# A change to a kernel

A Trainium2 kernel in raw Bass. Each change is traced through the code before it is run; then its result is given, and at the end why.

## The inputs

The reference program's inputs, by name, type and shape:

~~~text
L0_attn_x: float32 [4, 1024, 128]
L0_attn_W1: float32 [128, 256]
L0_attn_b1: float32 [256]
L0_attn_W2: float32 [128, 256]
L0_attn_b2: float32 [256]
L0_attn_conv_w: float32 [256, 4]
L0_attn_conv_b: float32 [256]
L0_attn_A_log: float32 [256, 16]
L0_attn_x_proj_w: float32 [256, 96]
L0_attn_dt_proj_w: float32 [64, 256]
L0_attn_dt_proj_b: float32 [256]
L0_attn_D_skip: float32 [256]
L0_attn_Wo: float32 [256, 128]
L0_attn_bo: float32 [128]
L0_ffn_router_w: float32 [8, 128]
L0_ffn_gate_w: float32 [8, 352, 128]
L0_ffn_up_w: float32 [8, 352, 128]
L0_ffn_down_w: float32 [8, 128, 352]
L0_c: float32 [4, 128]
L0_wmod: float32 [128, 768]
~~~

## The kernel

This version passes the check below. Parts that the changes do not touch are left out, as marked.

~~~python
from contextlib import ExitStack
import concourse.bass as bass
from concourse import mybir
fp32 = mybir.dt.float32
int32 = mybir.dt.int32
ALU = mybir.AluOpType
ACT = mybir.ActivationFunctionType
AX = mybir.AxisListType
ds = bass.ds
P = 128
BATCH, SEQ, HID = 4, 1024, 128
MLP, NSTATE, DTRANK, CONVK = 256, 16, 64, 4
EXPERTS, INTER, TOPK = 8, 352, 2
NTOK = BATCH * SEQ
HALVES = MLP // P
BANK = 512
CH = SEQ // P
SEG = SEQ // BANK
SEGS = NTOK // BANK
CS = BANK // P
STEPS = SEGS * NSTATE
# ... lines 22 to 24 left out
RING, S_SLOTS, DBU_BANKS, DA_SLOTS, C_GROUP, LAG = 6, 3, 3, 6, 4, 3
INNER = [(c * P, min(P, INTER - c * P)) for c in range(-(-INTER // P))]
NIN = len(INNER)
XS_SLOTS = 4
SHARED = BATCH - 1
def tiles_for(rows):
    return rows * TOPK * SEQ // P + EXPERTS - 1
SHARED_TILES, LAST_TILES = -(-tiles_for(SHARED) // XS_SLOTS) * XS_SLOTS, tiles_for(1)
TILES = SHARED_TILES + LAST_TILES
# ... lines 34 to 39 stand in the diff
        eng.wait_ge(signal, count)
def pool_chunks(k):
    s = k // NSTATE
    return 1 + k % 2 if s < 2 else k % 2 if s == SEGS - 1 else 1
def act_scaled(k):
    return sum(CS - pool_chunks(j) for j in range(k + 1))
def pool_scaled(k):
    return sum(pool_chunks(j) > 0 for j in range(k + 1))
# ... lines 48 to 53 stand in the diff
            return ctx.enter_context(nc.sbuf_tensor(name, shape, dt))
        def sem(name):
            return ctx.enter_context(nc.semaphore(name))
        xT = sb("xT", [P, NTOK])
        ident = sb("ident", [P, P])
# ... lines 59 to 65 stand in the diff
        w2 = sb("w2", [P, MLP])
        wo = sb("wo", [P, HALVES, HID])
        xproj = sb("xproj", [P, HALVES, PROJ])
        dtw = sb("dtw", [DTRANK, MLP])
# ... lines 70 to 80 left out
        cT = sb("cT", [P, BATCH])
        siluc = sb("siluc", [P, BATCH])
        mod = sb("mod", [P, 6, BATCH])
        modt = sb("modt", [P, 2, BATCH])
        gabo = sb("gabo", [P, BATCH])
        gahalf = sb("gahalf", [P, BATCH])
# ... lines 87 to 97 stand in the diff
        sq = [sb(f"sq{k}", [P, BANK]) for k in range(2)]
        hT = [sb(f"hT{k}", [P, HALO + BANK]) for k in range(2)]
        small = sb("small", [P, 2, 3, CS])
        u = sb("u", [P, 2, HALVES, BANK])
        gate = sb("gate", [P, 3, HALVES, BANK])
# ... lines 103 to 108 left out
        delta = sb("delta", [P, 2, HALVES, BANK])
        S = sb("S", [P, S_SLOTS, CS, MLP])
        dA = sb("dA", [P, DA_SLOTS, BANK])
        Cb = sb("Cb", [P, 2, C_GROUP, BANK])
        ring = sb("ring", [P, RING, HALVES, BANK])
# ... lines 114 to 120 stand in the diff
        stat = sb("stat", [P, 3, CS])
        prob = sb("prob", [P, SW])
        ahead = sb("ahead", [P, SW * EXPERTS])
        chosen = sb("chosen", [P, TOPK, RW])
        both = sb("both", [P, RW + RW + EXPERTS])
        ntile = sb("ntile", [P, EXPERTS])
        firsts = sb("firsts", [P, EXPERTS])
        starts = sb("starts", [P, EXPERTS])
        ends = sb("ends", [P, EXPERTS])
# ... lines 130 to 141 stand in the diff
        expert = sb("expert", [P, TILES], int32)
        ring_all = ring[:, :, :, :].rearrange("p r a t -> p (r a t)")
        wmod = ring_all[:, 0:6 * P].rearrange("p (k m) -> p k m", k=6)
        w1 = ring_all[:, 2 * BANK:2 * BANK + MLP]
        convb = ring_all[:, 4 * BANK:4 * BANK + MLP * CONVK]
        down_w = soft[:, :, :, :].rearrange("p k a t -> p (k a t)").rearrange("p (c m) -> p c m", c=NIN)
        experts_w = gateup_w[:, 0:EXPERTS * 2 * INTER].rearrange("p (e k i) -> p e k i", e=EXPERTS, k=2)
        GATH_SLOTS = 16
        gath = ring_all[:, 0:GATH_SLOTS * TOPK * HID].rearrange("p (q j h) -> p q j h", j=TOPK, h=HID)
        mix = ring_all[:, GATH_SLOTS * TOPK * HID:GATH_SLOTS * TOPK * HID + CH * HID].rearrange("p (c h) -> p c h", h=HID)
# ... lines 152 to 158 stand in the diff
        both_w = tiles_of(s_all, 4 * NIN * P, 2, INTER + NIN * P)
        psum = ctx.enter_context(nc.psum_tensor("psum", [P, 8 * BANK], fp32))
        def bank(i, n=1):
            return psum[:, i * BANK:(i + n) * BANK]
        PY = bank(0, 2)
        PYc = PY.rearrange("p (c m) -> p c m", c=CS)
        FB, FA, FT = bank(5), bank(6), bank(7)
# ... lines 166 to 168 left out
        PX, PM = bank(6)[:, 0:P], bank(7)
# ... lines 170 to 175 left out
        PIECES = ["fmean", "fvar", "frstd", "u0", "u1", "gate0", "gate1", "uT0", "uT1",
                  "xproj", "bt", "dt0", "dt1", "dT0", "dT1",
                  "yT0", "yT1", "wo", "tmean", "tvar", "trstd", "logit", "rows", "prefix"]
        filled = {n: sem(f"{n}_filled") for n in PIECES}
        read = {n: sem(f"{n}_read") for n in PIECES}
        loaded = {n: sem(f"load_{n}") for n in ("c", "attn", "gateup", "down")}
        loaded_x = [sem(f"loaded_x{b}") for b in range(BATCH)]
        zeroed = sem("zeroed")
        setup = sem("setup")
        siluc_ready, mod_filled, mod_step, a_exp, corr_ready, corr_filled, const_ready = (
            sem(n) for n in ("siluc_ready", "mod_filled", "mod_step", "a_exp", "corr_ready", "corr_filled", "const_ready"))
        sq_ready, lnv_ready, y0_ready, newton, halo_ready, h_ready = (
            [sem(f"{n}{k}") for k in range(2)] for n in ("sq_ready", "lnv_ready", "y0_ready", "newton", "halo_ready", "h_ready"))
        tanh_u, u_ready, gabo_added = sem("tanh_u"), sem("u_ready"), sem("gabo_added")
        av_ready, e_ready, lw_ready, w_ready, softplus_step, delta_ready = (
            sem(n) for n in ("av_ready", "e_ready", "lw_ready", "w_ready", "softplus_step", "delta_ready"))
        c_stored, c_loaded = sem("c_stored"), [sem(f"c_loaded{k}") for k in range(2)]
# ... lines 193 to 214 stand in the diff
        MOD_STEPS = 23
        CONSTS = 7
        PLACE_STEPS = 4
# ... lines 218 to 221 left out
        def writes(b):
            return 16 * b * TOPK * CS
# ... lines 224 to 228 left out
        SHARED_SEGS = SHARED * SEG
# ... lines 230 to 232 left out
        def tile_schedule(eng, tile, beside, combine):
            for t in range(MIX_STEP + BATCH * CH + 4):
# ... lines 235 to 237 left out
                if t < TILES + 2:
                    rnd = min(t // XS_SLOTS, (TILES - 1) // XS_SLOTS)
# ... lines 240 to 243 left out
        def _(sp):
            sp.dma_start(cT[:, :], cT_d).then_inc(loaded["c"], 16)
            sp.dma_start(wmod, wmod_d.rearrange("h (k m) -> h k m", k=6)).then_inc(loaded["c"], 16)
            sp.dma_start(bo[:, :], bo_d).then_inc(loaded["c"], 16)
            sp.dma_start(xT[:, 0:SEQ], xT_d[:, 0:SEQ]).then_inc(loaded_x[0], 16)
            sp.dma_start(w1, w1_d).then_inc(loaded["attn"], 16)
            sp.dma_start(convb, conv_d.rearrange("d k -> (d k)").partition_broadcast(P)).then_inc(loaded["attn"], 16)
            sp.dma_start(conv[:, :, :], conv_d.rearrange("(a p) m -> p a m", p=P)).then_inc(loaded["attn"], 16)
            sp.dma_start(cols[:, :, :], cols_d.rearrange("p (k a) -> p k a", k=5)).then_inc(loaded["attn"], 16)
            sp.dma_start(A[:, :, :], alog_d.rearrange("(a p) m -> p a m", p=P)).then_inc(loaded["attn"], 16)
            sp.dma_start(w2[:, :], w2_d).then_inc(loaded["attn"], 16)
            sp.dma_start(xproj[:, :, :], xproj_d.rearrange("(a p) m -> p a m", p=P)).then_inc(loaded["attn"], 16)
            sp.dma_start(dtw[:, :], dtw_d).then_inc(loaded["attn"], 16)
            sp.dma_start(wo[:, :, :], wo_d.rearrange("(a p) m -> p a m", p=P)).then_inc(loaded["attn"], 16)
            sp.dma_start(router[:, :], router_d).then_inc(loaded["attn"], 16)
            for b in range(1, BATCH):
                sp.dma_start(xT[:, b * SEQ:(b + 1) * SEQ], xT_d[:, b * SEQ:(b + 1) * SEQ]).then_inc(loaded_x[b], 16)
            def store_rows(f):
                sp.wait_ge(read["xproj"], f + 1)
                sp.dma_start(c_rows[f * NSTATE:(f + 1) * NSTATE, :], xp[DTRANK + NSTATE:PROJ, :]).then_inc(c_stored, 16)
            def load_rows(group_):
                first = group_ * C_GROUP
                sp.wait_ge(c_stored, 16 * (first // NSTATE + 1))
                wait(sp, prod_ready, first - C_GROUP)
                sp.dma_start(Cb[:, group_ % 2, :, :].rearrange("p n t -> p (n t)"),
                             c_rows[first:first + C_GROUP, :].rearrange("n t -> (n t)").partition_broadcast(P)
                             ).then_inc(c_loaded[group_ % 2], 16)
            store_rows(0)
# ... lines 272 to 284 stand in the diff
                clear(i)
            for s in range(SEGS):
                if s + 1 < SEGS:
# ... lines 288 to 295 left out
                if s == SEGS - 1:
                    sp.wait_ge(delta_ready, SEGS * HALVES)
# ... lines 298 to 306 left out
                            clear(early + (group_ - 2) * 3 + i)
            sp.wait_ge(read["dT1"], SEGS)
            sp.wait_ge(table_cleared, 16 * CLEARS)
# ... lines 310 to 351 stand in the diff
            nc.gpsimd.memset(ones[:, :], 1.0).then_inc(setup, 1)
# ... lines 353 to 360 stand in the diff
                                    pattern=[[1, P]], channel_multiplier=-1).then_inc(setup, 1)
            nc.gpsimd.affine_select(out=before[:, :, :], in_=before[:, :, :], compare_op=ALU.is_gt, fill=0.0, base=0,
                                    pattern=[[1, EXPERTS], [-1, EXPERTS]], channel_multiplier=0).then_inc(setup, 1)
            nc.gpsimd.affine_select(out=late[:, :], in_=late[:, :], compare_op=ALU.is_gt, fill=0.0, base=HALO,
# ... lines 365 to 376 stand in the diff
                if front is not None and gap == 17:
                    pool.wait_ge(read["fmean"], front + 1)
                    nc.gpsimd.tensor_scalar(xT[:, cut(front)], xT[:, cut(front)], gabo[:, front // SEG:front // SEG + 1], None,
                                            ALU.add).then_inc(gabo_added, 1)
# ... lines 381 to 386 stand in the diff
                s, n = divmod(k, NSTATE)
                own = pool_chunks(k)
                if own:
                    if n == 0:
                        pool.wait_ge(read["bt"], s + 1)
                        pool.wait_ge(read["dT1"], s + 1)
                    wait(pool, turned_in, HALVES * (k - S_SLOTS + 1))
# ... lines 394 to 396 left out
            pool.wait_ge(mod_step, MOD_STEPS)
# ... lines 398 to 402 left out
            for k in range(STEPS):
# ... lines 404 to 407 left out
                if s % SEG == 0:
                    nc.gpsimd.tensor_copy(state[:, n, :], ring[:, k % RING, :, BANK - 1]).then_inc(kept, 1)
                    pool.wait_ge(kept, s // SEG * NSTATE + n + 1)
                group_, own = divmod(k, C_GROUP)
                pool.wait_ge(c_loaded[group_ % 2], 16 * (group_ // 2 + 1))
                nc.gpsimd.tensor_tensor(ring[:, k % RING], ring[:, k % RING],
                                        Cb[:, group_ % 2, own, :].unsqueeze(1).to_broadcast([P, HALVES, BANK]),
# ... lines 415 to 443 stand in the diff
                return nc.tensor.matmul(out, lhsT, rhs, start=start, stop=stop)
            def turn(out, block_in, start=True):
                return nc.tensor.matmul(out, block_in, ident[0:block_in.shape[0], 0:block_in.shape[0]],
                                        is_transpose=True, start=start, stop=True, skip_group_check=True)
            last_read = {"FA": None, "FB": None, "FT": None}
# ... lines 449 to 561 left out
            def prefix(call):
# ... lines 563 to 565 left out
                def work(out):
                    product(out[:, 0:width], below[:, :], both[:, RW:RW + width], True, False)
                    for j in range(1, chunks + 1):
                        at = RW - j * EXPERTS
# ... lines 570 to 572 left out
            def gap_work(gap, window):
                front_, inner_, tail_ = places(gap, window)
                call = routed(window)
# ... lines 576 to 646 left out
            def gate_up(k, par):
                pe.wait_ge(xt_read, k + 1)
                pe.wait_ge(weights_copied, k + 1)
                wait(pe, silu_ready, k - 1)
# ... lines 651 to 653 left out
                wait(pe, inner_ready, k - 1)
                if k == 1:
                    pe.wait_ge(y_out, SEGS)
# ... lines 657 to 659 left out
            def down(k, par, e):
# ... lines 661 to 663 left out
                wait(pe, o_read, k - 1)
# ... lines 665 to 667 left out
                last.then_inc(o_filled, 1)
            def combine(m):
                h, rest = divmod(m, CH // SEG)
                if rest == 0 and 1 <= h <= BATCH * SEG:
                    h -= 1
                    wait(pe, mt_read, h)
                    pe.wait_ge(mixed, (h + 1) * (CH // SEG * TOPK))
# ... lines 675 to 677 left out
            def tile(k, par, rnd):
                if k == SHARED_TILES:
                    pe.wait_ge(table, 3)
                if k + 1 < TILES:
                    slot = (par + 1) % XS_SLOTS
# ... lines 683 to 695 stand in the diff
            def square(name, f, k):
                act.wait_ge(read[name], f + 1)
                nc.scalar.activation(sq[k][:, :], xc[k][:, :], ACT.Square).then_inc(sq_ready[k], 1)
# ... lines 699 to 704 left out
            def modulate(name, f, k):
                b = f // SEG
                act.wait_ge(read[name], f + 1)
                nc.scalar.activation(hT[k][:, HALO:HALO + BANK], xc[k][:, :], ACT.Identity, scale=mod[:, 3 * k + 1, b:b + 1],
                                     bias=mod[:, 3 * k, b:b + 1]).then_inc(h_ready[k], 1)
            def front(gap, f):
# ... lines 711 to 716 left out
                if gap == 25:
                    wait(act, filled["gate1"], f)
                    old = zeros[:, 0:HALO] if f % SEG == 0 else hT[0][:, BANK:HALO + BANK]
                    nc.scalar.copy(hT[0][:, 0:HALO], old).then_inc(halo_ready[0], 1)
                    act.wait_ge(halo_ready[0], f + 1)
                    modulate("frstd", f, 0)
                if gap in (30, 3):
                    a = int(gap == 3)
                    act.wait_ge(filled[f"u{a}"], f + 1)
                    nc.scalar.activation(u[:, f % 2, a, :], FA, ACT.Tanh, scale=0.5, bias=zhalf[:, a:a + 1]
                                         ).then_inc(read[f"u{a}"], 1)
                if gap == 4:
                    act.wait_ge(read["u1"], f + 1)
# ... lines 730 to 737 left out
            def project(gap, f):
# ... lines 739 to 746 left out
                if gap in (13, 15):
                    a = (gap - 13) // 2
                    act.wait_ge(filled[f"dt{a}"], f + 1)
                    wait(act, delta_ready, f * HALVES)
                    nc.scalar.activation(ev[:, a, :], FB, ACT.Abs, bias=cols[:, 3, a:a + 1]).then_inc(av_ready, 1)
                    nc.scalar.activation(rv[:, a, :], FB, ACT.Relu, bias=cols[:, 3, a:a + 1]).then_inc(read[f"dt{a}"], 1)
# ... lines 753 to 759 left out
                if gap in (18, 21):
                    a = (gap - 18) // 3
                    act.wait_ge(read["dt1"], f + 1)
                    wait(act, delta_ready, f * HALVES + a)
                    nc.scalar.activation(FB, ev[:, a, :], ACT.Identity, bias=1.0).then_inc(w_ready, 1)
            def tail(gap, f):
                if gap == 6:
                    act.wait_ge(summed, NSTATE * HALVES * (f + 1))
                    nc.scalar.copy(ysb[:, :, :].rearrange("p c m -> p (c m)"), PY).then_inc(y_out, 1)
# ... lines 769 to 775 left out
            def routing(gap, f):
                if gap == 0:
                    act.wait_ge(route, f * ROUTE_STEPS + 2)
                    nc.scalar.activation(FT[:, 2 * SW:3 * SW], FT[:, SW:2 * SW], ACT.Exp).then_inc(prob_exp, 1)
                if gap == 6:
# ... lines 781 to 787 stand in the diff
                    routing(gap, window - 2)
                if tail_ is not None:
                    tail(gap, tail_)
# ... lines 791 to 794 left out
            def scale_in(k):
                s, n = divmod(k, NSTATE)
                if n == 0:
                    act.wait_ge(read["bt"], s + 1)
                    act.wait_ge(read["dT1"], s + 1)
                wait(act, turned_in, HALVES * (k - S_SLOTS + 1))
# ... lines 801 to 803 left out
            def decay(k, a):
# ... lines 805 to 807 left out
                wait(act, scanned, k * HALVES + a - DA_SLOTS + 1)
                nc.scalar.activation(dA[:, (k * HALVES + a) % DA_SLOTS, :], delta[:, s % 2, a, :], ACT.Exp,
                                     scale=A[:, a, n:n + 1]).then_inc(da_ready, 1)
            act.wait_ge(loaded["c"], 48)
            nc.scalar.activation(siluc[:, :], cT[:, :], ACT.Silu).then_inc(siluc_ready, 1)
            act.wait_ge(loaded["attn"], 16 * ATTN_LOADS)
# ... lines 814 to 820 stand in the diff
            for k in (0, 1):
                scale_in(k)
                for a in range(HALVES):
                    decay(k, a)
            for k in range(STEPS):
# ... lines 826 to 837 left out
            act.wait_ge(turned_in, STEPS * HALVES)
            act.wait_ge(loaded["gateup"], 32)
            act.wait_ge(group, GROUP_STEPS)
            def copy_weights(k, par):
                if k == SHARED_TILES:
                    act.wait_ge(table, 3)
                wait(act, u_filled, k - 1)
                e = act.value_load(expert[0:1, ds(k, 1)], min_val=0, max_val=EXPERTS - 1)
                nc.scalar.copy(both_w[:, par % 2, :], gateup_w[:, ds(e * 2 * INTER, INTER + NIN * P)]).then_inc(weights_copied, 1)
            copy_weights(0, 0)
            def tile(k, par, rnd):
                if k + 1 < TILES:
                    copy_weights(k + 1, par + 1)
                if k < TILES:
                    act.wait_ge(g_filled, k + 1)
                    wait(act, inner_ready, k - 1)
                    nc.scalar.activation(silu[:, par % 2, :], PG(par)[:, 0:NIN * P], ACT.Silu).then_inc(silu_ready, 1)
            def combine(m):
                h, rest = divmod(m - 3, CH // SEG)
# ... lines 857 to 863 left out
        def _(dve):
# ... lines 865 to 950 left out
            def routing(gap, f):
# ... lines 952 to 973 left out
                if gap == 4:
                    at = g * SW if b == BATCH - 1 else 0
# ... lines 976 to 991 left out
            def tile_places(total, most, then):
                over = past[:, 0:EXPERTS * most].rearrange("p (e k) -> p e k", e=EXPERTS)
                shape = [P, EXPERTS, most]
# ... lines 995 to 1001 left out
            def positions(call):
# ... lines 1003 to 1006 left out
                cut_ = slice(g * CS, g * CS + chunks)
                s = [call * PLACE_STEPS]
                def then(ins):
                    ins.then_inc(place, 1)
                    s[0] = s[0] + 1
                    dve.wait_ge(place, s[0])
                total = FT[:, width:width + EXPERTS]
                slot = FT[:, 2 * RW:2 * RW + width]
                picked = FT[:, 4 * RW:4 * RW + TOPK * width].rearrange("p (j w) -> p j w", j=TOPK)
                found = FT[:, 6 * RW:6 * RW + TOPK * chunks].rearrange("p (j c) -> p j c", j=TOPK)
                dve.wait_ge(filled["prefix"], call + 1)
# ... lines 1018 to 1021 left out
                then(V.tensor_tensor(by_expert(slot), by_expert(FT[:, 0:width]),
                                     starts[:, :].unsqueeze(1).to_broadcast([P, chunks, EXPERTS]), ALU.add))
                if not last:
                    then(V.tensor_tensor(starts[:, :], starts[:, :], total, ALU.add))
                then(V.tensor_tensor(picked, chosen[:, :, 0:width], slot.unsqueeze(1).to_broadcast([P, TOPK, width]), ALU.mult))
# ... lines 1027 to 1038 stand in the diff
                V.tensor_tensor(pt, tile_f[:, 0:n].unsqueeze(2).to_broadcast(shape),
                                ends[:, :].unsqueeze(1).to_broadcast(shape), ALU.is_ge).then_inc(signal, 1)
                dve.wait_ge(signal, count + 1)
                V.reduce_sum(expert_f[:, 0:n], pt, AX.X).then_inc(signal, 1)
                dve.wait_ge(signal, count + 2)
                V.scalar_tensor_tensor(expert[:, first:first + n], expert_f[:, 0:n], float(EXPERTS - 1), zeros[:, 0:n],
# ... lines 1045 to 1051 stand in the diff
                    ins.then_inc(group, 1)
                    s[0] += 1
                    if more:
# ... lines 1055 to 1063 stand in the diff
                if gap == 10:
                    shape = [P, EXPERTS, SHARED * CH]
                    then(V.tensor_tensor(over, free[:, :].unsqueeze(2).to_broadcast(shape),
                                         tile_128[:, 0:SHARED * CH].unsqueeze(1).to_broadcast(shape), ALU.is_gt), True)
                    then(V.reduce_sum(ntile[:, :], over, AX.X))
# ... lines 1069 to 1076 left out
                if gap == 14:
                    shape = [P, SHARED_TILES, EXPERTS]
# ... lines 1079 to 1082 left out
                if gap == 16:
                    then(V.scalar_tensor_tensor(expert[:, 0:SHARED_TILES], expert_f[:, :], float(EXPERTS - 1),
                                                zeros[:, 0:SHARED_TILES], ALU.min, ALU.add))
                if gap == 17:
                    then(V.tensor_tensor(pt, pt, free[:, :].unsqueeze(1).to_broadcast([P, SHARED_TILES, EXPERTS]), ALU.mult))
                if gap == 18:
# ... lines 1089 to 1103 stand in the diff
                call = routed(window)
                if 0 <= window - 2 < SEGS:
# ... lines 1106 to 1112 stand in the diff
                if inner_ is not None:
                    project(gap, inner_)
                if front_ is not None:
                    front(gap, front_)
            def scan(k, a):
                s, n = divmod(k, NSTATE)
                if a == 0:
                    wait(dve, summed, HALVES * (k - RING + 1))
                    if s % SEG:
                        dve.wait_ge(kept, s // SEG * NSTATE + n + 1)
                dve.wait_ge(turned_in, k * HALVES + a + 1)
                dve.wait_ge(da_ready, k * HALVES + a + 1)
                V.tensor_tensor_scan(ring[:, k % RING, a, :], dA[:, (k * HALVES + a) % DA_SLOTS, :], db(k, a),
                                     state[:, n, a:a + 1] if s % SEG else 0.0, ALU.mult, ALU.add).then_inc(scanned, 1)
            V.memset(mean_w[:, :], 1.0 / HID).then_inc(mod_step, 1)
            V.memset(eps[:, :], LN_EPS).then_inc(mod_step, 1)
            V.memset(half[:, :], 0.5).then_inc(mod_step, 1)
            V.memset(both[:, :], 0.0).then_inc(mod_step, 1)
            V.memset(corr_in[:, :, :], 0.0).then_inc(mod_step, 1)
# ... lines 1132 to 1140 stand in the diff
            V.tensor_copy(mod[:, :, :], bank(4)[:, 0:6 * BATCH].rearrange("p (k b) -> p k b", k=6)).then_inc(mod_step, 1)
            dve.wait_ge(mod_step, 13)
            gates = mod[:, 2:6:3, :]
            V.tensor_scalar(modt[:, :, :], gates, -1.0, 0.25, ALU.mult, ALU.max).then_inc(mod_step, 1)
            dve.wait_ge(mod_step, 14)
            V.tensor_tensor(modt[:, :, :], modt[:, :, :], gates, ALU.max).then_inc(mod_step, 1)
            V.tensor_scalar(mod[:, 1:5:3, :], mod[:, 1:5:3, :], 1.0, None, ALU.add).then_inc(mod_step, 1)
            dve.wait_ge(mod_step, 16)
            V.tensor_scalar(gates, gates, 0.0, 2.0, ALU.is_ge, ALU.mult).then_inc(mod_step, 1)
            dve.wait_ge(mod_step, 17)
            V.scalar_tensor_tensor(gates, gates, -1.0, modt[:, :, :], ALU.add, ALU.mult).then_inc(mod_step, 1)
            dve.wait_ge(mod_step, 18)
            V.tensor_scalar(gabo[:, :], mod[:, 2, :], bo[:, 0:1], None, ALU.mult).then_inc(mod_step, 1)
            V.tensor_scalar(gahalf[:, :], mod[:, 2, :], 0.5, None, ALU.mult).then_inc(mod_step, 1)
            dve.wait_ge(loaded["attn"], 16 * ATTN_LOADS)
            for a in range(HALVES):
                V.tensor_scalar(Ddiag[:, a, :], ident[:, :], cols[:, 4, a:a + 1], None, ALU.mult).then_inc(mod_step, 1)
            V.tensor_scalar(b2half[:, :], cols[:, 1, :], 0.5, None, ALU.mult).then_inc(mod_step, 1)
            dve.wait_ge(mod_step, MOD_STEPS)
# ... lines 1160 to 1162 left out
            V.reduce_sum(zhalf[:, :], conv[:, :, :], AX.X).then_inc(const_ready, 1)
# ... lines 1164 to 1168 left out
            V.tensor_tensor(zhalf[:, :], zhalf[:, :], cols[:, 2, :], ALU.add).then_inc(const_ready, 1)
# ... lines 1170 to 1190 left out
            def turned(k, par):
                dve.wait_ge(xt_filled, k + 1)
                wait(dve, u_filled, k - 1)
                V.tensor_copy(xsT[:, par % 2, :], PX).then_inc(xt_read, 1)
            def tile(k, par, rnd):
                if k + 1 < TILES:
                    turned(k + 1, par + 1)
# ... lines 1198 to 1204 stand in the diff
                    dve.wait_ge(u_filled, k + 1)
                    wait(dve, o_filled, k - 1)
                    V.tensor_tensor(innerT[:, par % 2, :], silu[:, par % 2, :], PU(par)[:, 0:NIN * P], ALU.mult
                                    ).then_inc(inner_ready, 1)
            def combine(m):
                b, c = divmod(m, CH)
                if m == 0:
# ... lines 1212 to 1221 stand in the diff
                h, rest = divmod(m - 1, CH // SEG)
                if rest == 0 and 1 <= h <= BATCH * SEG:
                    h -= 1
                    cut = slice(h * BANK, (h + 1) * BANK)
# ... lines 1226 to 1230 left out
def kernel(**inputs):
# ... lines 1232 to 1236 left out
    at, ff = "L0_attn_", "L0_ffn_"
# ... lines 1238 to 1253 left out
    token_tables, result_tables = (
        [nc.dram_tensor(f"{name}{k}", (n, HID), mb.dt.float32, kind="Internal").ap() for k, n in enumerate(sizes)]
# ... lines 1256 to 1260 left out
~~~

## The check

Each version is built for the chip and then run in the instruction-level simulator with its race detector on. The run must end, and the outputs must be finite and agree with the reference within bounds. A version can fail by a data race, a semaphore race, a deadlock, NaN or inf, wrong values, a read of memory that it has not written, or a refusal by the build. The simulator fills memory that was never written with NaN and refuses most reads of bytes that still belong to an earlier tile. The race detector takes semaphore waits and drains, with what follows from them, as order. Queue order serves between TensorE's matmuls and transposes, except in the row-tile case below; on another engine it does not order a compute instruction's write after an earlier compute instruction's read, whatever the distance. It also counts as data races, when nothing orders them, two engines on one PSUM bank and 32-partition quadrant, reads included; two matmuls from different row tiles of one tiling mode into one bank and quadrant; and two Pool instructions in which different Q7 cores both read or both write the same 16 partitions, the cores being counted from each operand's start partition. A wait on an engine's compute instruction covers its earlier compute instructions. Most reads of SBUF or PSUM bytes last written under another tensor's name are refused, padding included.

## Change 1, to the kernel above

~~~diff
--- before.py
+++ after.py
@@ -34,6 +34,7 @@
 REGION = SHARED * SEQ + P
 SPARE_TILES = SHARED_TILES - SHARED * TOPK * SEQ // P
 MIX_STEP = SHARED_TILES + 6
+ROW = HID + 8
 TAIL_GAP, TAIL_TILES = 7, 17
 def wait(eng, signal, count):
     if not (isinstance(count, int) and count <= 0):
@@ -48,6 +49,9 @@
 def adaln_kernel(nc, xT_d, w1_d, w2_d, wo_d, xproj_d, dtw_d, alog_d, conv_d, cols_d, bo_d, router_d,
                  gate_d, up_d, down_d, cT_d, wmod_d, outT_d, xs_d, ys_d):
     c_rows = nc.dram_tensor("c_rows", (SEGS * NSTATE, BANK), fp32, kind="Internal").ap()
+    token_rows = [nc.dram_tensor(f"token_rows{k}", (n, ROW), fp32, kind="Internal").ap()
+                  for k, n in enumerate((EXPERTS * REGION + SPARE_TILES * P, LAST_TILES * P))]
+    results = nc.dram_tensor("results", (TOPK * NTOK + TILES * P, HID), fp32, kind="Internal").ap()
     ctx = ExitStack()
     with ctx:
         def sb(name, shape, dt=fp32):
@@ -59,7 +63,7 @@
         mean_w = sb("mean_w", [P, P])
         ones = sb("ones", [P, P])
         below = sb("below", [P, P])
-        zeros = sb("zeros", [P, HID])
+        zeros = sb("zeros", [P, ROW])
         eps = sb("eps", [P, 1])
         half = sb("half", [P, 1])
         w1c = sb("w1c", [P, CONVK, MLP])
@@ -87,11 +91,13 @@
         before = sb("before", [P, EXPERTS, EXPERTS])
         tile_i = sb("tile_i", [P, SHARED_TILES], int32)
         tile_f = sb("tile_f", [P, SHARED_TILES])
+        place_i = sb("place_i", [P, TOPK * CH], int32)
+        place_f = sb("place_f", [P, TOPK, CH])
+        aside_i = sb("aside_i", [P, TILES], int32)
+        aside = sb("aside", [P, TILES])
         lane_i = sb("lane_i", [P, 1], int32)
-        lane_f = sb("lane_f", [P, 1])
         tile_128 = sb("tile_128", [P, SHARED_TILES])
         region_f = sb("region_f", [P, EXPERTS])
-        region_end = sb("region_end", [P, EXPERTS])
         region_1 = sb("region_1", [P, EXPERTS])
         HALO = CONVK - 1
         xc = [sb(f"xc{k}", [P, BANK]) for k in range(2)]
@@ -114,7 +120,7 @@
         state = sb("state", [P, NSTATE, HALVES])
         ysb = sb("ysb", [P, CS, MLP])
         yg = sb("yg", [P, HALVES, BANK])
-        h2r = sb("h2r", [P, CH, HID])
+        h2r = sb("h2r", [P, TOPK, CH, ROW])
         gateup_w = sb("gateup_w", [P, EXPERTS * 2 * INTER + NIN * P - INTER])
         RW = CH * EXPERTS
         SW = CS * EXPERTS
@@ -130,12 +136,9 @@
         totals = sb("totals", [P, EXPERTS])
         pairs8 = sb("pairs8", [P, EXPERTS, EXPERTS])
         pos = sb("pos", [P, TOPK, CH], int32)
-        pos_all = sb("pos_all", [P, SHARED * TOPK, CH])
-        pos_g = sb("pos_g", [P, BATCH * TOPK * CH], int32)
         free = sb("free", [P, EXPERTS])
-        shift = sb("shift", [P, SHARED * TOPK * CH * EXPERTS])
-        moved = sb("moved", [P, SHARED * TOPK * CH])
         tile_row = sb("tile_row", [P, SHARED_TILES], int32)
+        result_at = sb("result_at", [P, 2 * XS_SLOTS], int32)
         wsel = sb("wsel", [P, BATCH, TOPK, CH])
         past = sb("past", [P, SHARED_TILES * EXPERTS])
         expert_f = sb("expert_f", [P, SHARED_TILES])
@@ -152,7 +155,7 @@
         def tiles_of(area, at, count, width=P):
             return area[:, at:at + count * width].rearrange("p (k h) -> p k h", k=count)
         front_all = uT[:, :, :].rearrange("p c m -> p (c m)")
-        xs, xsT = tiles_of(front_all, 0, XS_SLOTS), tiles_of(front_all, XS_SLOTS * P, 2)
+        xs, xsT = tiles_of(front_all, 0, XS_SLOTS, ROW), tiles_of(front_all, (XS_SLOTS + 1) * P, 2)
         ob = tiles_of(xc[0], 0, XS_SLOTS)
         s_all = S[:, :, :, :].rearrange("p r c m -> p (r c m)")
         silu, innerT = (tiles_of(s_all, 2 * k * NIN * P, 2, NIN * P) for k in range(2))
@@ -193,22 +196,23 @@
         scaled_act, scaled_pool, turned_in, da_ready, scanned, kept, prod_ready, summed, y_out, x1_ready = (
             sem(n) for n in ("scaled_act", "scaled_pool", "turned_in", "da_ready", "scanned", "kept", "prod_ready", "summed",
                              "y_out", "x1_ready"))
-        route, prob_exp, chosen_ready, pos_ready, table_cleared, rowstep, place, table, group = (
-            sem(n) for n in ("route", "prob_exp", "chosen_ready", "pos_ready", "table_cleared",
+        route, prob_exp, chosen_ready, places_ready, table_cleared, rowstep, place, table, group = (
+            sem(n) for n in ("route", "prob_exp", "chosen_ready", "places_ready", "table_cleared",
                              "rowstep", "place", "table", "group"))
         written = [sem(f"written{g}") for g in range(SEG)]
         xs_loaded = [sem(f"xs_loaded{k}") for k in range(XS_SLOTS)]
         xt_filled, xt_read, weights_copied, g_filled, u_filled, silu_ready, inner_ready, o_filled, o_read = (
             sem(n) for n in ("xt_filled", "xt_read", "weights_copied", "g_filled", "u_filled", "silu_ready", "inner_ready",
                              "o_filled", "o_read"))
-        ys_stored = [sem(f"ys_stored{k}") for k in range(XS_SLOTS)]
-        gathered = [sem(f"gathered{k}") for k in range(GATH_SLOTS)]
+        given = [sem(f"given{k}") for k in range(XS_SLOTS)]
+        places_read = sem("places_read")
+        results_loaded = [sem(f"results_loaded{k}") for k in range(GATH_SLOTS // CS)]
         mixed, mt_filled, mt_read, stored = (
             sem(n) for n in ("mixed", "mt_filled", "mt_read", "stored"))
         ATTN_LOADS = 10
         FRONT = 13
-        SETUP = 12
-        TABLE_GAP, GROUP_STEPS = 9, 17
+        SETUP = 15
+        TABLE_GAP, GROUP_STEPS = 9, 13
         CLEAR_TILES = 8
         SHARED_CLEARS = -(-(EXPERTS * REGION // P + SPARE_TILES) // CLEAR_TILES)
         CLEARS = SHARED_CLEARS + -(-LAST_TILES // CLEAR_TILES)
@@ -272,13 +276,13 @@
             load_rows(0)
             load_rows(1)
             def clear(i):
-                table_, piece, tiles = (xs_d[0], i, EXPERTS * REGION // P + SPARE_TILES) if i < SHARED_CLEARS else (
-                    xs_d[1], i - SHARED_CLEARS, LAST_TILES)
+                table_, piece, tiles = (token_rows[0], i, EXPERTS * REGION // P + SPARE_TILES) if i < SHARED_CLEARS else (
+                    token_rows[1], i - SHARED_CLEARS, LAST_TILES)
                 first = piece * CLEAR_TILES
                 n = min(CLEAR_TILES, tiles - first)
                 sp.dma_start(table_[first * P:(first + n) * P, :].rearrange("(k p) h -> p k h", p=P),
-                             zeros[:, :].unsqueeze(1).to_broadcast([P, n, HID])).then_inc(table_cleared, 16)
-            sp.wait_ge(zeroed, 1)
+                             zeros[:, :].unsqueeze(1).to_broadcast([P, n, ROW])).then_inc(table_cleared, 16)
+            sp.wait_ge(zeroed, 2)
             per_seg = NSTATE // C_GROUP
             early = SHARED_CLEARS - 2 * per_seg * 3
             for i in range(early):
@@ -310,42 +314,43 @@
             for g in range(SEG):
                 sp.wait_ge(written[g], writes(SHARED))
             sp.wait_ge(group, GROUP_STEPS)
-            rounds, shared_rounds = -(-TILES // XS_SLOTS), SHARED_TILES // XS_SLOTS
-            def load(i, k, shared):
-                t = i * XS_SLOTS + k
+            def load(t):
+                shared = t < SHARED_TILES
                 row = (sp.value_load(tile_row[0:1, ds(t, 1)], min_val=0, max_val=EXPERTS * REGION + (SPARE_TILES - 1) * P)
                        if shared else (t - SHARED_TILES) * P)
-                if not isinstance(i, int) or i > 0:
-                    sp.wait_ge(xt_filled, t + (1 - XS_SLOTS))
-                sp.dma_start(xs[:, k, :], xs_d[1 - shared][ds(row, P), :]).then_inc(xs_loaded[k], 16)
-            for k in range(XS_SLOTS):
-                load(0, k, True)
-            def store(i, k, shared):
-                t = i * XS_SLOTS + k
-                sp.wait_ge(o_read, t + 1)
-                sp.dma_start(ys_d[1 - shared][ds((t if shared else t - SHARED_TILES) * P, P), :], ob[:, k, :]
-                             ).then_inc(ys_stored[k], 16)
-            for k in range(XS_SLOTS):
-                load(1, k, True)
-            cuts = [0, shared_rounds - 2, shared_rounds, rounds - 3]
-            for first, end in zip(cuts, cuts[1:]):
-                if first == shared_rounds - 2:
+                wait(sp, xt_filled, t - XS_SLOTS + 1)
+                wait(sp, places_read, t - XS_SLOTS + 1)
+                sp.dma_start(xs[:, t % XS_SLOTS, :], token_rows[1 - shared][ds(row, P), :]).then_inc(xs_loaded[t % XS_SLOTS], 16)
+            def load_results(h):
+                at = h % (GATH_SLOTS // CS)
+                wait(sp, mixed, TOPK * CS * (h - GATH_SLOTS // CS + 1))
+                for j in range(TOPK):
+                    first = j * NTOK + h * BANK
+                    sp.dma_start(gath[:, at * CS:(at + 1) * CS, j, :],
+                                 results[first:first + BANK, :].rearrange("(c p) h -> p c h", p=P)).then_inc(results_loaded[at], 16)
+            def results_given(tiles):
+                for k in range(XS_SLOTS):
+                    sp.wait_ge(given[k], 16 * len(range(k, tiles, XS_SLOTS)))
+            for t in range(TILES):
+                if t == SHARED_TILES:
                     for g in range(SEG):
                         sp.wait_ge(written[g], writes(BATCH))
-                for i in range(first, end):
-                    for k in range(XS_SLOTS):
-                        load(i + 2, k, first < shared_rounds - 2)
-                        store(i, k, first < shared_rounds)
-            for t in range((rounds - 3) * XS_SLOTS, TILES):
-                i, k = divmod(t, XS_SLOTS)
-                if t + 2 * XS_SLOTS < TILES:
-                    load(i + 2, k, False)
-                store(i, k, False)
-            for k in range(XS_SLOTS):
-                sp.wait_ge(ys_stored[k], 16 * len(range(k, TILES, XS_SLOTS)))
+                load(t)
+                if t == SHARED_TILES + 8:
+                    results_given(SHARED_TILES)
+                    sp.wait_ge(summed, STEPS * HALVES)
+                    for h in range(GATH_SLOTS // CS):
+                        load_results(h)
+                if t in (SHARED_TILES + 16, SHARED_TILES + 20):
+                    load_results((t - SHARED_TILES) // CS)
+            results_given(TILES)
+            for h in range(SHARED_SEGS, SEGS):
+                load_results(h)
         @block.gpsimd
         def _(pool):
-            nc.gpsimd.memset(zeros[:, :], 0.0).then_inc(zeroed, 1)
+            nc.gpsimd.memset(zeros[:, 0:HID], 0.0).then_inc(zeroed, 1)
+            nc.gpsimd.memset(zeros[:, HID:], float(2 * TOPK * NTOK)).then_inc(zeroed, 1)
+            nc.gpsimd.memset(h2r[:, :, :, HID:], 0.0).then_inc(setup, 1)
             nc.gpsimd.memset(ident[:, :], 0.0).then_inc(setup, 1)
             nc.gpsimd.memset(below[:, :], 1.0).then_inc(setup, 1)
             nc.gpsimd.memset(before[:, :, :], 1.0).then_inc(setup, 1)
@@ -353,8 +358,10 @@
             nc.gpsimd.memset(late[:, :], 1.0).then_inc(setup, 1)
             nc.gpsimd.memset(gateup_w[:, EXPERTS * 2 * INTER:], 0.0).then_inc(setup, 1)
             nc.gpsimd.iota(tile_i[:, :], pattern=[[1, SHARED_TILES]], base=0, channel_multiplier=0).then_inc(setup, 1)
+            nc.gpsimd.iota(place_i[:, :], pattern=[[NTOK, TOPK], [P, CH]], base=0, channel_multiplier=1).then_inc(setup, 1)
+            nc.gpsimd.iota(aside_i[:, :], pattern=[[P, TILES]], base=TOPK * NTOK, channel_multiplier=1).then_inc(setup, 1)
             nc.gpsimd.iota(lane_i[:, :], pattern=[[1, 1]], base=0, channel_multiplier=1).then_inc(setup, 1)
-            pool.wait_ge(setup, 8)
+            pool.wait_ge(setup, 11)
             nc.gpsimd.affine_select(out=ident[:, :], in_=ident[:, :], compare_op=ALU.not_equal, fill=1.0, base=0,
                                     pattern=[[-1, P]], channel_multiplier=1).then_inc(setup, 1)
             nc.gpsimd.affine_select(out=below[:, :], in_=below[:, :], compare_op=ALU.is_gt, fill=0.0, base=0,
@@ -365,12 +372,20 @@
                                     pattern=[[-1, CONVK]], channel_multiplier=-1).then_inc(setup, 1)
             def scatter(b, c):
                 for j in range(TOPK):
-                    nc.gpsimd.indirect_dma_start(xs_d[int(b == BATCH - 1)],
+                    nc.gpsimd.indirect_dma_start(token_rows[int(b == BATCH - 1)],
                                                  bass.IndirectOffsetOnAxis(ap=pos[:, j, c:c + 1], axis=0),
-                                                 h2r[:, c, :], None).then_inc(written[c // CS], 16)
+                                                 h2r[:, j, c, :], None).then_inc(written[c // CS], 16)
+            def add_places(call, f):
+                b, g = divmod(f, SEG)
+                cut_ = slice(0, CH) if call == SHARED_SEGS else slice(g * CS, (g + 1) * CS)
+                for half_ in range(SEG) if call == SHARED_SEGS else (g,):
+                    wait(pool, written[half_], writes(b))
+                nc.gpsimd.tensor_scalar(h2r[:, :, cut_, HID], place_f[:, :, cut_], float(b * SEQ), None, ALU.add
+                                        ).then_inc(places_ready, 1)
             def scatter_ready(call, f):
                 pool.wait_ge(table_cleared, 16 * CLEARS if call == SHARED_SEGS else 16 * SHARED_CLEARS)
-                pool.wait_ge(pos_ready, call + 1)
+                pool.wait_ge(read["prefix"], call + 1)
+                pool.wait_ge(places_ready, call + 1)
                 pool.wait_ge(read["rows"], f + 1)
             def gap_work(gap, window):
                 front, _, _ = places(gap, window)
@@ -381,6 +396,7 @@
                 f = routed(window)
                 if f is not None and f < SHARED_SEGS and gap in (9, 14, 20, 26):
                     if gap == 9:
+                        add_places(f, f)
                         scatter_ready(f, f)
                     scatter(f // SEG, f % SEG * CS + (9, 14, 20, 26).index(gap))
             def scale_in(k):
@@ -415,29 +431,29 @@
                                         ALU.mult).then_inc(prod_ready, 1)
                 gap_work(2 * n, s)
                 gap_work(2 * n + 1, s)
-            scatter_ready(SHARED_SEGS, SEGS - 1)
-            for c in range(CH):
-                pool.wait_ge(o_filled, TAIL_TILES + 2 * c)
-                scatter(BATCH - 1, c)
-            for g in range(SEG):
-                pool.wait_ge(written[g], writes(BATCH))
-            pool.wait_ge(summed, STEPS * HALVES)
-            for b in range(BATCH):
-                shared = b < SHARED
-                if b in (0, SHARED):
-                    for k in range(XS_SLOTS):
-                        pool.wait_ge(ys_stored[k], 16 * len(range(k, SHARED_TILES if shared else TILES, XS_SLOTS)))
-                    pool.wait_ge(group, GROUP_STEPS)
-                    pool.wait_ge(read["prefix"], SHARED_SEGS + 1)
-                for c in range(CH):
-                    if shared:
-                        pool.wait_ge(o_filled, min(SHARED_TILES + b * CH + c, TILES))
-                    wait(pool, mixed, TOPK * (b * CH + c + 1 - GATH_SLOTS))
-                    for j in range(TOPK):
-                        i = (b * TOPK + j) * CH + c
-                        nc.gpsimd.indirect_dma_start(gath[:, (b * CH + c) % GATH_SLOTS, j, :], None, ys_d[1 - shared],
-                                                     bass.IndirectOffsetOnAxis(ap=pos_g[:, i:i + 1], axis=0)
-                                                     ).then_inc(gathered[(b * CH + c) % GATH_SLOTS], 16)
+            def read_places(t):
+                slot, rnd = t % XS_SLOTS, t // XS_SLOTS
+                pool.wait_ge(xs_loaded[slot], 16 * (rnd + 1))
+                wait(pool, given[slot], 16 * (rnd - 1))
+                nc.gpsimd.tensor_tensor(result_at[:, t % (2 * XS_SLOTS):t % (2 * XS_SLOTS) + 1], xs[:, slot, HID:HID + 1],
+                                        aside[:, t:t + 1], ALU.min).then_inc(places_read, 1)
+            add_places(SHARED_SEGS, SEGS - 1)
+            for t in range(2):
+                read_places(t)
+            for t in range(TILES):
+                if t + 2 < TILES:
+                    read_places(t + 2)
+                c, rest = divmod(t - TAIL_TILES - 1, 3)
+                if rest == 0 and 0 <= c < CH:
+                    if c == 0:
+                        scatter_ready(SHARED_SEGS, SEGS - 1)
+                    scatter(BATCH - 1, c)
+                pool.wait_ge(places_read, t + 1)
+                pool.wait_ge(o_read, t + 1)
+                nc.gpsimd.indirect_dma_start(results,
+                                             bass.IndirectOffsetOnAxis(ap=result_at[:, t % (2 * XS_SLOTS):t % (2 * XS_SLOTS) + 1],
+                                                                       axis=0),
+                                             ob[:, t % XS_SLOTS, :], None).then_inc(given[t % XS_SLOTS], 16)
         @block.tensor
         def _(pe):
             def product(out, lhsT, rhs, start=True, stop=True):
@@ -683,13 +699,13 @@
                     extra = 1 if par + 1 == XS_SLOTS else 0
                     pe.wait_ge(xs_loaded[slot], 16 * (rnd + extra + 1))
                     wait(pe, xt_read, k + 1)
-                    turn(PX, xs[:, slot, :]).then_inc(xt_filled, 1)
+                    turn(PX, xs[:, slot, 0:HID]).then_inc(xt_filled, 1)
                 if k < TILES:
                     gate_up(k, par)
                 if 0 <= k - 1 < TILES:
                     down(k - 1, par - 1, pe.value_load(expert[0:1, ds(k - 1, 1)], min_val=0, max_val=EXPERTS - 1))
             pe.wait_ge(xs_loaded[0], 16)
-            turn(PX, xs[:, 0, :]).then_inc(xt_filled, 1)
+            turn(PX, xs[:, 0, 0:HID]).then_inc(xt_filled, 1)
             tile_schedule(pe, tile, beside, combine)
         @block.scalar
         def _(act):
@@ -781,7 +797,9 @@
                     b, g = divmod(f, SEG)
                     act.wait_ge(filled["rows"], f + 1)
                     wait(act, written[g], writes(b))
-                    nc.scalar.copy(h2r[:, g * CS:(g + 1) * CS, :].rearrange("p c h -> p (c h)"), FT).then_inc(read["rows"], 1)
+                    nc.scalar.copy(h2r[:, :, g * CS:(g + 1) * CS, 0:HID],
+                                   FT.rearrange("p (c h) -> p c h", c=CS).unsqueeze(1).to_broadcast([P, TOPK, CS, HID])
+                                   ).then_inc(read["rows"], 1)
             def gap_work(gap, window):
                 front_, inner_, tail_ = places(gap, window)
                 if 0 <= window - 2 < SEGS:
@@ -814,7 +832,7 @@
             nc.scalar.activation(A[:, :, :], A[:, :, :], ACT.Exp).then_inc(a_exp, 1)
             act.wait_ge(mod_step, MOD_STEPS)
             act.wait_ge(const_ready, CONSTS)
-            act.wait_ge(zeroed, 1)
+            act.wait_ge(zeroed, 2)
             for window in (-2, -1):
                 for gap in range(GAPS):
                     gap_work(gap, window)
@@ -1027,12 +1045,9 @@
                 then(V.reduce_sum(found, picked.rearrange("p j (c e) -> p j c e", e=EXPERTS), AX.X))
                 for half_ in range(SEG) if last else (g,):
                     wait(dve, written[half_], writes(b))
-                V.tensor_copy(pos[:, :, cut_], found).then_inc(pos_ready, 1)
+                V.tensor_copy(pos[:, :, cut_], found).then_inc(read["prefix"], 1)
                 if last:
-                    V.tensor_copy(pos_g[:, SHARED * TOPK * CH:].rearrange("p (j c) -> p j c", j=TOPK), found).then_inc(read["prefix"], 1)
                     experts_of(SHARED_TILES, LAST_TILES, table, 0)
-                else:
-                    V.tensor_copy(pos_all[:, b * TOPK:(b + 1) * TOPK, cut_], found).then_inc(read["prefix"], 1)
             def experts_of(first, n, signal, count):
                 shape = [P, n, EXPERTS]
                 pt = past[:, 0:n * EXPERTS].rearrange("p (k e) -> p k e", e=EXPERTS)
@@ -1045,7 +1060,7 @@
                                        ALU.min, ALU.add).then_inc(signal, 1)
                 return pt
             def shared_table(gap):
-                s = [{9: 0, 10: 1, 11: 3, 12: 5, 13: 6, 14: 7, 15: 8, 16: 9, 17: 10, 18: 11, 19: 12, 20: 13, 21: 14, 22: 15}[gap]]
+                s = [{9: 0, 10: 1, 11: 3, 12: 5, 13: 6, 14: 7, 15: 8, 16: 9, 17: 10, 18: 11, 19: 12}[gap]]
                 if s[0]:
                     dve.wait_ge(group, s[0])
                 def then(ins, more=False):
@@ -1055,9 +1070,6 @@
                         dve.wait_ge(group, s[0])
                 over = past[:, 0:EXPERTS * SHARED * CH].rearrange("p (e k) -> p e k", e=EXPERTS)
                 pt = past[:, 0:SHARED_TILES * EXPERTS].rearrange("p (k e) -> p k e", e=EXPERTS)
-                n = SHARED * TOPK * CH
-                kept_at = pos_all[:, :, :].rearrange("p j c -> p (j c)")
-                sh = shift[:, :].rearrange("p (k e) -> p k e", e=EXPERTS)
                 if gap == 9:
                     dve.wait_ge(read["prefix"], SHARED_SEGS)
                     then(V.tensor_tensor(free[:, :], starts[:, :], region_f[:, :], ALU.subtract))
@@ -1089,15 +1101,6 @@
                     then(V.reduce_sum(expert_f[:, :], pt, AX.X))
                 if gap == 19:
                     then(V.tensor_tensor(tile_row[:, :], tile_128[:, :], expert_f[:, :], ALU.add))
-                if gap == 20:
-                    shape = [P, n, EXPERTS]
-                    then(V.tensor_tensor(sh, kept_at.unsqueeze(2).to_broadcast(shape),
-                                         region_end[:, :].unsqueeze(1).to_broadcast(shape), ALU.is_ge))
-                if gap == 21:
-                    then(V.tensor_tensor(sh, sh, free[:, :].unsqueeze(1).to_broadcast([P, n, EXPERTS]), ALU.mult))
-                if gap == 22:
-                    then(V.reduce_sum(moved[:, :], sh, AX.X), True)
-                    then(V.tensor_tensor(pos_g[:, 0:n], kept_at, moved[:, :], ALU.subtract))
                     assert s[0] == GROUP_STEPS, s
             def gap_work(gap, window):
                 front_, inner_, tail_ = places(gap, window)
@@ -1106,7 +1109,7 @@
                     routing(gap, window - 2)
                 if call is not None and gap == 7:
                     positions(call)
-                if window == SEGS - 1 and TABLE_GAP <= gap < TABLE_GAP + 14:
+                if window == SEGS - 1 and TABLE_GAP <= gap < TABLE_GAP + 11:
                     shared_table(gap)
                 if tail_ is not None:
                     tail(gap, tail_)
@@ -1132,9 +1135,9 @@
             dve.wait_ge(setup, SETUP)
             V.tensor_copy(tile_f[:, :], tile_i[:, :]).then_inc(mod_step, 1)
             V.tensor_scalar(tile_128[:, :], tile_i[:, :], float(P), None, ALU.mult).then_inc(mod_step, 1)
-            V.tensor_scalar(region_end[:, :], tile_i[:, 1:EXPERTS + 1], float(REGION), None, ALU.mult).then_inc(mod_step, 1)
             V.memset(region_1[:, :], float(REGION)).then_inc(mod_step, 1)
-            V.tensor_copy(lane_f[:, :], lane_i[:, :]).then_inc(mod_step, 1)
+            V.tensor_copy(place_f[:, :, :], place_i[:, :].rearrange("p (j c) -> p j c", j=TOPK)).then_inc(mod_step, 1)
+            V.tensor_copy(aside[:, :], aside_i[:, :]).then_inc(mod_step, 1)
             V.tensor_scalar(region_f[:, :], tile_i[:, 0:EXPERTS], float(REGION), None, ALU.mult).then_inc(mod_step, 1)
             V.tensor_scalar(starts[:, :], tile_i[:, 0:EXPERTS], float(REGION), None, ALU.mult).then_inc(mod_step, 1)
             dve.wait_ge(mod_filled, 1)
@@ -1198,7 +1201,7 @@
                 if 0 <= k - 2 < TILES:
                     slot = (par - 2) % XS_SLOTS
                     dve.wait_ge(o_filled, k - 1)
-                    wait(dve, ys_stored[slot], 16 * (rnd + (-1 if par < 2 else 0)))
+                    wait(dve, given[slot], 16 * (rnd + (-1 if par < 2 else 0)))
                     V.tensor_copy(ob[:, slot, :], PO(par)).then_inc(o_read, 1)
                 if k < TILES:
                     dve.wait_ge(silu_ready, k + 1)
@@ -1212,10 +1215,11 @@
                     dve.wait_ge(prod_ready, STEPS)
                     dve.wait_ge(summed, STEPS * HALVES)
                 if b < BATCH:
+                    at = m % GATH_SLOTS // CS
                     wait(dve, mt_filled, (m - CH) // (CH // SEG) + 1)
-                    dve.wait_ge(gathered[m % GATH_SLOTS], 16 * TOPK * (m // GATH_SLOTS + 1))
-                    V.tensor_scalar(mix[:, c, :], gath[:, m % GATH_SLOTS, 0, :], wsel[:, b, 0, c:c + 1], None, ALU.mult
-                                    ).then_inc(mixed, 1)
+                    dve.wait_ge(results_loaded[at], 16 * TOPK * (m // GATH_SLOTS + 1))
+                    V.tensor_tensor(mix[:, c, :], gath[:, m % GATH_SLOTS, 0, :], wsel[:, b, 0, c:c + 1].to_broadcast([P, HID]),
+                                    ALU.mult).then_inc(mixed, 1)
                     dve.wait_ge(mixed, 2 * m + 1)
                     V.scalar_tensor_tensor(mix[:, c, :], gath[:, m % GATH_SLOTS, 1, :], wsel[:, b, 1, c:c + 1],
                                            mix[:, c, :], ALU.mult, ALU.add).then_inc(mixed, 1)
~~~

### Trace

**Step 1. Hunks in order.**
- Constant `ROW = 136`.
- DRAM `token_rows` has 26,624 and 2,944 rows of 136. `results` has 8192 + 79·128 = 18,304 rows.
- `zeros` widens to 136. `place_i/f` and `aside_i/aside` are added; `lane_f` and `region_end` go.
- `h2r` becomes [P,2,8,136]. `pos_all`, `pos_g`, `shift` and `moved` go; `result_at` [P,8] comes.
- `xs` slots are 136 wide and `xsT` starts at 640.
- Semaphores `places_ready`, `given`, `places_read` and `results_loaded` are added. `SETUP` is 15, `GROUP_STEPS` 13.
- SP clears with `zeros`, loads tiles and loads results. Pool writes places, reads them and scatters results.
- PE reads `xs[..0:HID]`. ACT copies rows twice. DVE drops table gaps 20 to 22, waits `given` and mixes by `results_loaded`.

**Step 2. Setup counts.** Eight setup instructions stood before `wait_ge(setup, 8)`. The `h2r` memset and two iotas make 11, and four `affine_select` make 15, which equals `SETUP`. DVE: five memsets, then `tile_f` 6, `tile_128` 7, `region_1` 8, `place_f` 9, `aside` 10, `region_f` 11, `starts` 12, `mod` 13. `dve.wait_ge(mod_step, 13)` fits. Two went and two came, so 23 holds. Pool waits for `MOD_STEPS` before the main loop, so `place_f` and `aside` are written before its reads.

**Step 3. Group table.** Gap 19 begins at 12 and ends at 13. The assert now belongs to gap 19, and `TABLE_GAP + 11` runs gaps 9 to 19. Counts agree.

**Step 4. Space and shapes.** `h2r` grows 4,608 bytes per partition, with about 0.8 KiB of other additions; about 2.2 KiB leaves. The total cannot be formed from the printed lines. `xs` uses columns 0:544 and `xsT` 640:896 of a 1024-column area, without overlap. The ACT copy has three free dims, reads PSUM and writes SBUF. Pool touches only SBUF. The `tensor_tensor` in mix has two SBUF inputs from the same start partition. Nothing illegal appears.

**Step 5. Does `h2r` get overwritten under a scatter?** ACT waits `written[g]` at `writes(b)` = 128b, and `add_places` waits the same. The scatter waits `read["prefix"]`, `places_ready` and `read["rows"]`. ACT writes columns 0:128 and Pool column 128, which are disjoint bytes. Columns 129:136 come from the memset, waited at 11.

**Step 6. Tile ring.** `load(4)` waits `xt_filled` 1 and `places_read` 1, so both readers of slot 0 are done. `read_places(8)` waits `given[0]` ≥ 16, covering tile 0, the last user of `result_at` column 0. Tile 4's DMA cannot fill that count early: it needs `o_read` 5, before which DVE waits `given[0]` ≥ 16. In the middle, tile 40 needs `given[0]` ≥ 144, which is tiles 0, 4, …, 32. At the end, tile 78 is copied with `rnd` 19 and waits 304, all 19 earlier users of slot 2.

**Step 7. Deadlock?** Pool blocks at t = 18 on the last prefix after giving tiles 0 to 17, so DVE can proceed through tile 21's copy. The body placing the tail is left out; `TAIL_TILES` = 17 is consistent with it finishing first. The last scatter is at t = 39, before SP's wait at tile 56. SP's first `load_results` follows `load(64)`, needing `places_read` ≥ 61, hence `o_read` 58 (DVE step 59). DVE first needs results at step 62. Blocks h = 4 and 5 need `mixed` 8 and 16, reached at steps 65 and 69, and are loaded after tiles 72 and 76. No cycle appears.

**Step 8. Result loads.** `results_given(56)` waits 224 on each slot; tile 56 cannot add before tile 52 has landed. Rows 0:3072 and 4096:7168 are then complete. The two DMAs on `results_loaded[at]` total 32, and DVE waits for the full 32. Real places are `j*NTOK + b*SEQ + c*128 + p`, unique and below 8192. The values read are right. While these reads run, last-batch tiles scatter into the same tensor, though to other rows.

**Step 9. Where do padding rows go?** The cleared marker is `float(2 * TOPK * NTOK)` = 16384, and `read_places` takes `ALU.min` with `aside` = 8192 + 128t + p. For t = 0 that is 8192 to 8319, and for t = 55 it is 15232 to 15359, all below the marker and distinct. At t = 64 aside is 16384 to 16511, and at t = 78 it is 18176 to 18303. From t = 64 the minimum is 16384 for every padding lane, so aside rows stop being distinct.

**Step 10. Does this happen?** The last batch fills 2,048 of 23·128 = 2,944 rows, leaving 896 padding rows. Tiles 56 to 63 hold only 1,024 rows in all, and experts pad to whole tiles, so tiles at the end normally are empty or partial. Tiles 77 and 78, when empty, write row 16384 from all 128 lanes each.

**Step 11. Does anything order those writes?** Pool waits `places_read` t+1 and `o_read` t+1, then issues on `given[t % 4]`. Through DVE's wait only tile t−4 is complete. Tiles 77 and 78 sit on slots 1 and 2, with no wait between them. DMA Bandwidth & Descriptors in the Trainium skill states that DMAs through one engine or queue are not ordered without a completion wait, and that a scatter's indices must be unique within one DMA. Both are broken at row 16384. The row is in bounds and never loaded, so values stay right; the conflict is a write-after-write race.

**Step 12. Does the detector see it?** The earlier code had pairs of scatters in flight into one table, on distinct rows. A detector by actual rows accepts those and reports row 16384. One by whole tensor for reads against scatters would report step 8's overlap. One that leaves indirect targets out would report neither. The printed lines do not settle this.

**Step 13. Weighing.** Semaphore counts, slot reuse and values close. The open fault is the marker lying inside the aside range, giving unordered scatters to one DRAM row. The forecast is a data race, with a pass likely if indirect targets are not followed.

Verdict before the run: it fails with a data race (chance of passing: 46 in 100).

### Result

The version was refused by the build.

~~~text
AssertionError: tensor_tensor on nc.gpsimd: an integer min needs in0, in1 and out of one dtype, got dt.float32, dt.float32 and dt.int32 (neuron-cc: NCC_EBIR028 "Integer TensorTensor operation min requires matching dtypes for all operands"); convert first, or use nc.vector.tensor_tensor
  line 1262, in kernel: adaln_kernel(nc, *args, out, token_tables, result_tables)
  line 349, in adaln_kernel: @block.gpsimd
  line 442, in _: read_places(t)
  line 438, in read_places: nc.gpsimd.tensor_tensor(result_at[:, t % (2 * XS_SLOTS):t % (2 * XS_SLOTS) + 1], xs[:, slot, HID:HID + 1],
~~~

## Trying a fix

The message names `read_places`: `nc.gpsimd.tensor_tensor` with `ALU.min` has in0 `xs[:, slot, HID:HID + 1]` and in1 `aside[:, t:t + 1]` in float32, but out `result_at` in int32. By the message, an integer min in a Pool `tensor_tensor` needs one dtype throughout. The change added that line; step 4 passed it as legal. A repair has to take the minimum in float32 and convert it in a second, ordered instruction. Column `t` of `aside` is used once, so it can hold the minimum without new space. No other printed Pool `tensor_tensor` mixes dtypes. Behind this refusal stands what steps 9 to 11 found: the marker 16384 lies inside the aside rows 8192 to 18303, so padding lanes from tile 64 on share row 16384. The marker has to exceed 18303.

~~~diff
--- before.py
+++ after.py
@@ -206,5 +206,5 @@
                              "o_filled", "o_read"))
         given = [sem(f"given{k}") for k in range(XS_SLOTS)]
-        places_read = sem("places_read")
+        places_read, places_cut = sem("places_read"), sem("places_cut")
         results_loaded = [sem(f"results_loaded{k}") for k in range(GATH_SLOTS // CS)]
         mixed, mt_filled, mt_read, stored = (
@@ -350,5 +350,5 @@
         def _(pool):
             nc.gpsimd.memset(zeros[:, 0:HID], 0.0).then_inc(zeroed, 1)
-            nc.gpsimd.memset(zeros[:, HID:], float(2 * TOPK * NTOK)).then_inc(zeroed, 1)
+            nc.gpsimd.memset(zeros[:, HID:], float(4 * TOPK * NTOK)).then_inc(zeroed, 1)
             nc.gpsimd.memset(h2r[:, :, :, HID:], 0.0).then_inc(setup, 1)
             nc.gpsimd.memset(ident[:, :], 0.0).then_inc(setup, 1)
@@ -436,6 +436,9 @@
                 pool.wait_ge(xs_loaded[slot], 16 * (rnd + 1))
                 wait(pool, given[slot], 16 * (rnd - 1))
-                nc.gpsimd.tensor_tensor(result_at[:, t % (2 * XS_SLOTS):t % (2 * XS_SLOTS) + 1], xs[:, slot, HID:HID + 1],
-                                        aside[:, t:t + 1], ALU.min).then_inc(places_read, 1)
+                nc.gpsimd.tensor_tensor(aside[:, t:t + 1], xs[:, slot, HID:HID + 1], aside[:, t:t + 1], ALU.min
+                                        ).then_inc(places_cut, 1)
+                pool.wait_ge(places_cut, t + 1)
+                nc.gpsimd.tensor_copy(result_at[:, t % (2 * XS_SLOTS):t % (2 * XS_SLOTS) + 1], aside[:, t:t + 1]
+                                      ).then_inc(places_read, 1)
             add_places(SHARED_SEGS, SEGS - 1)
             for t in range(2):
~~~

The minimum is now float32 throughout, and the copy converts whole numbers exactly after its wait on `places_cut`. `places_read` still rises by one per tile and still covers the read of `xs`. Marker 32768 exceeds every aside row, so padding rows stay distinct. One semaphore is added and no SBUF. The build stopped early, so open risks are left-out lines, and a detector that treats `results` as a whole while last-batch scatters overlap its loads. Chance of passing: 70 in 100.

The patched version was refused by the build.

~~~text
AssertionError: tensor_tensor on nc.gpsimd: min with in0 dt.float32, in1 dt.float32 and out dt.float32 has no Pool-engine datapath: with a floating-point out the Pool engine runs only pow, or add, subtract and mult on floating-point inputs (neuron-cc: NCC_IBIR766 "the Pool engine only supports pow/add/subtract/mult for float TensorTensor", or NCC_IXCG966 / NCC_IXCG083 when in0 is a 32- or 64-bit integer); use nc.vector.tensor_tensor
  line 1265, in kernel: adaln_kernel(nc, *args, out, token_tables, result_tables)
  line 349, in adaln_kernel: @block.gpsimd
  line 445, in _: read_places(t)
  line 438, in read_places: nc.gpsimd.tensor_tensor(aside[:, t:t + 1], xs[:, slot, HID:HID + 1], aside[:, t:t + 1], ALU.min
~~~

### A second try, on top of the first

The run shows that the first dtype fault is gone, but that patch fell short: it kept the minimum in a Pool `tensor_tensor`. The new message names in0, in1 and out as float32 and says that Pool has no datapath for a floating-point `min`; its float `tensor_tensor` does only pow, add, subtract and mult. Both refusals come from taking the minimum of `read_places` with a Pool `tensor_tensor`. The message points to `nc.vector.tensor_tensor`, and the printed DVE code already takes float32 inputs to int32 `expert` with `ALU.min`. So the minimum belongs in DVE's `turned`. There `xt_filled` at `k + 1` follows PE's wait on `xs_loaded`, and a wait on `given` at `16 * (k // XS_SLOTS - 1)` frees the `result_at` column of tile k−8. Other printed Pool `tensor_scalar` and `tensor_tensor` calls only add or multiply.

~~~diff
--- before.py
+++ after.py
@@ -206,5 +206,5 @@
                              "o_filled", "o_read"))
         given = [sem(f"given{k}") for k in range(XS_SLOTS)]
-        places_read, places_cut = sem("places_read"), sem("places_cut")
+        places_read = sem("places_read")
         results_loaded = [sem(f"results_loaded{k}") for k in range(GATH_SLOTS // CS)]
         mixed, mt_filled, mt_read, stored = (
@@ -432,19 +432,6 @@
                 gap_work(2 * n, s)
                 gap_work(2 * n + 1, s)
-            def read_places(t):
-                slot, rnd = t % XS_SLOTS, t // XS_SLOTS
-                pool.wait_ge(xs_loaded[slot], 16 * (rnd + 1))
-                wait(pool, given[slot], 16 * (rnd - 1))
-                nc.gpsimd.tensor_tensor(aside[:, t:t + 1], xs[:, slot, HID:HID + 1], aside[:, t:t + 1], ALU.min
-                                        ).then_inc(places_cut, 1)
-                pool.wait_ge(places_cut, t + 1)
-                nc.gpsimd.tensor_copy(result_at[:, t % (2 * XS_SLOTS):t % (2 * XS_SLOTS) + 1], aside[:, t:t + 1]
-                                      ).then_inc(places_read, 1)
             add_places(SHARED_SEGS, SEGS - 1)
-            for t in range(2):
-                read_places(t)
             for t in range(TILES):
-                if t + 2 < TILES:
-                    read_places(t + 2)
                 c, rest = divmod(t - TAIL_TILES - 1, 3)
                 if rest == 0 and 0 <= c < CH:
@@ -1199,4 +1186,8 @@
                 wait(dve, u_filled, k - 1)
                 V.tensor_copy(xsT[:, par % 2, :], PX).then_inc(xt_read, 1)
+                slot, at = k % XS_SLOTS, k % (2 * XS_SLOTS)
+                wait(dve, given[slot], 16 * (k // XS_SLOTS - 1))
+                V.tensor_tensor(result_at[:, at:at + 1], xs[:, slot, HID:HID + 1], aside[:, k:k + 1], ALU.min
+                                ).then_inc(places_read, 1)
             def tile(k, par, rnd):
                 if k + 1 < TILES:
~~~

DVE can take this minimum and write int32. At step k it handles tile k+1 and waits for tile k−7 to be given; Pool can give that tile after `o_read`, raised at step k−5, so no cycle appears. SP still waits for `places_read` before it reloads a slot. The patch assumes that `k` is a plain number and that a left-out line turns tile 0. The `results` overlap remains untested. Chance of passing: 68 in 100.

The patched version passed the check.

The run confirms that DVE may take this minimum into int32 and that the order passes; the patched version was not run on a chip. The patch cures the fault for the check and gives up Pool's reading of places. The first try's "A repair has to take the minimum in float32 and convert it in a second, ordered instruction" was false: one DVE instruction takes the float32 inputs to the int32 output. The marker hunk was never tested alone. "The marker has to exceed 18303" is too strict: 18303 itself would do. That tile 0 is turned by a left-out line was a guess, stated as one.

## Why change 1 failed

Pool's `tensor_tensor` runs no min into an int32 output from float32 inputs, and no float min at all; both rules come from the build's messages. Before the change no printed Pool instruction made an index: DVE wrote `pos` by `tensor_copy` and `pos_g` by a `tensor_copy` for the last batch and a subtracting `tensor_tensor` for the others, all into int32. Whether the check would have reported the repeated row 16384 was not run.

On a chip. The build refuses this version, so no program exists and nothing reaches a chip.

The trace in hindsight. Step 4 went wrong with "Pool touches only SBUF … Nothing illegal appears." It looked at memory, partitions and shape, but not at the operation and dtypes of the new Pool instruction. Steps 6 and 9 took the min as legal while counting slots and rows. The printed code showed the mix: `sb("result_at", [P, 2 * XS_SLOTS], int32)` beside `sb("aside", [P, TILES])`, whose default is fp32. It was the only added `gpsimd.tensor_tensor`; the other added Pool arithmetic, in `add_places`, is an all-fp32 add.

The marker arithmetic in steps 9 and 10 recounts correctly, and the patched version does not have the repeated row. Step 11's repeated index within one scatter needs only a tile from 64 on with two padding lanes, not an empty tile; whether tiles 77 and 78 both have padding depends on the routing. The overlap of result loads with last-batch scatters, raised in steps 8 and 12, remains in the patched version and passed the check. Step 13 ranked a possible race first although the build comes before any simulation.

To carry over. When a change adds a Pool `tensor_tensor`, write down its operation and the declared dtype of both inputs and the output. By the messages, an integer min there needs one dtype for both inputs and the output, and with a floating-point output Pool runs only pow, or add, subtract and mult on floating-point inputs; on DVE the same min from float32 into int32 passed.
